# A change to a kernel

A Trainium2 kernel in raw Bass. Each change is traced through the code before it is run; then its result is given, and at the end why.

## The inputs

From the reference program:

~~~python
kernel_name = 'mk_gps_d1_gnn_r8_a14c37'
~~~

The reference program's inputs, by name, type and shape:

~~~text
x: float32 [1250, 768]
src: int32 [40000]
dst: int32 [40000]
L0_gnn_W1: float32 [768, 1024]
L0_gnn_a_src1: float32 [4, 256]
L0_gnn_a_dst1: float32 [4, 256]
L0_gnn_b1: float32 [1024]
L0_gnn_g1: float32 [1024]
L0_gnn_be1: float32 [1024]
L0_gnn_Wr1: float32 [768, 1024]
L0_gnn_br1: float32 [1024]
L0_gnn_W2: float32 [1024, 768]
L0_gnn_a_src2: float32 [1, 768]
L0_gnn_a_dst2: float32 [1, 768]
L0_gnn_b2: float32 [768]
L0_gnn_g2: float32 [768]
L0_gnn_be2: float32 [768]
L0_gnn_Wr2: float32 [1024, 768]
L0_gnn_br2: float32 [768]
L0_mix_W_qkv: float32 [768, 2304]
L0_mix_b_qkv: float32 [2304]
L0_mix_W_out: float32 [768, 768]
L0_mix_b_out: float32 [768]
L0_ffn_gate_w: float32 [768, 4]
L0_ffn_gate_b: float32 [4]
L0_ffn_gate_center: float32 [4]
L0_ffn_w1: float32 [4, 768, 384]
L0_ffn_b1: float32 [4, 384]
L0_ffn_w2: float32 [4, 384, 768]
L0_ffn_b2: float32 [4, 768]
~~~

## The kernel

This version passes the check below. Parts that the changes do not touch are left out, as marked.

~~~python
from contextlib import ExitStack
import concourse.bass as bass
from concourse import mybir
F32 = mybir.dt.float32
BF16 = mybir.dt.bfloat16
U16 = mybir.dt.uint16
I32 = mybir.dt.int32
ALU = mybir.AluOpType
ACT = mybir.ActivationFunctionType
AX_X = mybir.AxisListType.X
NEG = -1.0e30
KB = 256
N, D = 1250, 768
R = 125
T = N // R
KD = D // 128
HEADS, HID = 4, 256
# ... lines 18 to 20 left out
CH = 125
QC = 4
QUADS = EDGES // (CH * QC)
WW = 50
WINDOWS = N // WW
# ... lines 26 to 31 stand in the diff
MIX_EPS = 1e-6
class Shared:
    pass
class Chain:
    def __init__(self, eng, s):
        self.eng, self.sem, self.count = eng, s, 0
    def __call__(self, ins):
        self.count += 1
        ins.then_inc(self.sem, 1)
        self.eng.wait_ge(self.sem, self.count)
def area(m, kb, words, parts=128):
    return m.arena[0:parts, int(kb * KB):int(kb * KB) + words]
def rows_of(v, n=R):
    return v.rearrange("(o n) -> o n", o=1).broadcast_to([n, v.shape[0]])
# ... lines 46 to 49 left out
def moments(dve, link, stats, t, src, mv, done):
# ... lines 51 to 53 left out
    dve.bn_stats(stats[0:R, t % 2, 0:6], src[:, 0:half]).then_inc(link.sem, 1)
# ... lines 55 to 57 left out
def mixer_phase(nc, m, io):
    X = area(m, 0, T * D, R).rearrange("p (t c) -> p t c", t=T)
    QT = area(m, 30, KD * N).rearrange("p (k n) -> p k n", k=KD)
    K = area(m, 60, T * D, R).rearrange("p (t c) -> p t c", t=T)
    V = area(m, 120, T * D, R).rearrange("p (t c) -> p t c", t=T)
    W_SLOT = [area(m, 150 + 9 * i, KD * 384).rearrange("p (k c) -> p k c", k=KD) for i in range(2)]
    XN = [area(m, 168 + 3 * i, D, R) for i in range(2)]
    KVB = area(m, 168, KD * 256).rearrange("p (k a c) -> p k a c", k=KD, a=2)
    BROW = area(m, 174, 2 * D, R)
    BO = area(m, 180, D, R)
    TM = [area(m, 183 + 2 * i, 500) for i in range(2)]
    BD = area(m, 187, 128)
    BQ = area(m, 187.5, KD)
    XNT, ps = m.XNT, m.ps
    x_in, w_in = m.sems("x_in", T), m.sems("w_qkv_in", 2)
    b_in, const_ok = m.sem("b_in"), m.sem("const_ok")
    mv_ok, sd_ok, xn_ok, xt_ok, xnt_ok, xb_ok = (m.sem(s) for s in ("mv_ok", "sd_ok", "xn_ok", "xt_ok", "xnt_ok", "xb_ok"))
    prod_ok, prod_out, min_ok, exp_ok, phi_ok = (m.sem(s) for s in ("prod_ok", "prod_out", "min_ok", "exp_ok", "phi_ok"))
    kv_ok, kvb_ok, y_ok, yt_ok, o_ok, o_out, res_out = (
        m.sem(s) for s in ("kv_ok", "kvb_ok", "y_ok", "yt_ok", "o_ok", "o_out", "res_out"))
    dve_own = m.sem("dve_own1")
    UNITS = ([("q", s, (i, j)) for s in range(2) for i in range(3) for j in range(3)]
# ... lines 80 to 83 left out
    def unit_out(u):
        kind, s, at = UNITS[u]
# ... lines 86 to 89 left out
    with nc.Block() as block:
        @block.sync
        def _(sp):
# ... lines 93 to 96 left out
            sp.dma_start(BROW, rows_of(io.b_qkv[D:3 * D])).then_inc(b_in, 16)
            sp.dma_start(BO, rows_of(io.b_out)).then_inc(b_in, 16)
            with nc.allow_non_contiguous_dma(reason="768 words, once"):
                sp.dma_start(BQ, io.b_qkv[0:D].rearrange("(k p) -> p k", p=128)).then_inc(b_in, 16)
# ... lines 101 to 109 left out
        def _(pool):
            pool.memset(m.ident[:], 0.0).then_inc(const_ok, 1)
            pool.memset(m.ones[:], 1.0).then_inc(const_ok, 1)
# ... lines 113 to 115 left out
            pool.affine_select(out=m.ident[:], in_=m.ident[:], compare_op=ALU.not_equal, fill=1.0, base=0,
                               pattern=[[-1, 128]], channel_multiplier=1).then_inc(const_ok, 1)
# ... lines 118 to 122 left out
            pool.wait_ge(b_in, 48)
            for t in range(T):
                pool.wait_ge(xn_ok, t + 1)
                pool.tensor_tensor(X[:, t, :], X[:, t, :], BO, ALU.add).then_inc(xb_ok, 1)
# ... lines 127 to 134 left out
        def _(act):
            def copy_xt(t):
                for j in range(2):
                    act.wait_ge(xt_ok, 2 * t + j + 1)
# ... lines 139 to 141 left out
            for t in range(T):
                act.wait_ge(mv_ok, t + 1)
                act.activation(m.sd[0:R, t:t + 1], m.mv[0:R, t, 1:2], ACT.Sqrt, bias=m.eps[0:R, :]).then_inc(sd_ok, 1)
# ... lines 145 to 153 left out
        def _(dve):
            link = Chain(dve, dve_own)
            def normalise(t):
                dve.wait_ge(sd_ok, t + 1)
                link(dve.reciprocal(m.rstd[0:R, t:t + 1], m.sd[0:R, t:t + 1]))
                if t >= 2:
                    dve.wait_ge(xt_ok, 2 * (t - 1))
                dve.tensor_scalar(XN[t % 2], X[:, t, :], m.mv[0:R, t, 0:1], m.rstd[0:R, t:t + 1],
                                  ALU.subtract, ALU.mult).then_inc(xn_ok, 1)
# ... lines 163 to 168 left out
            dve.wait_ge(b_in, 48)
            def finish_phi(u):
# ... lines 171 to 173 left out
                dve.scalar_tensor_tensor(out=z, in0=z, scalar=0.0, in1=tm, op0=ALU.max, op1=ALU.add).then_inc(phi_ok, 1)
# ... lines 175 to 198 left out
            for u in range(2 * T):
                s, t = divmod(u, T)
                dve.wait_ge(o_ok, u + 1)
                part = X[:, t, 384 * s:384 * s + 384]
                dve.tensor_tensor(part, ps[0:R, 4 + u % 4, 0:384], part, ALU.add).then_inc(o_out, 1)
        @block.tensor
        def _(pe):
            pe.wait_ge(const_ok, 7)
            for t in range(T):
                pe.wait_ge(xn_ok, t + 1)
                for j in range(2):
                    if t >= 2:
                        pe.wait_ge(xnt_ok, 2 * (t - 2) + j + 1)
                    for k in range(3):
                        tr = pe.transpose(ps[:, 2 * (t % 2) + j, R * k:R * k + R],
# ... lines 214 to 216 left out
            for u, (kind, s, at) in enumerate(UNITS):
# ... lines 218 to 222 left out
                for k in range(KD):
# ... lines 224 to 228 left out
                    mm = pe.matmul(ps[0:p, u % 4, 0:w], a, b, start=k == 0, stop=k == KD - 1)
# ... lines 230 to 232 left out
            for j in range(KD):
# ... lines 234 to 238 left out
                for t in range(T):
                    mm = pe.matmul(ps[:, 4 + j % 2, 128:256], K[:, t, c], m.ones[0:R, :], start=t == 0, stop=t == T - 1)
# ... lines 241 to 249 left out
            for u in range(2 * T):
# ... lines 251 to 254 left out
                for k in range(KD):
                    mm = pe.matmul(ps[0:R, 4 + u % 4, 0:384], QT[:, k, R * t:R * t + R], W_SLOT[s][:, k, :],
                                   start=k == 0, stop=k == KD - 1)
                mm.then_inc(o_ok, 1)
class Graph:
# ... lines 260 to 286 left out
        self.hot_ok, self.hot_free, self.count_ok, self.c_ok, self.cb_ok, self.mask_ps, self.mask_ok = (
            m.sem(s) for s in ("hot_ok", "hot_free", "count_ok", "c_ok", "cb_ok", "gmask_ps", "gmask_ok"))
# ... lines 289 to 301 left out
    def pool_constants(self, pool):
        ok = self.const_ok
        pool.iota(self.WSTART, [[WW, WINDOWS]], base=0, channel_multiplier=0, allow_small_or_imprecise_dtypes=True).then_inc(ok, 1)
        pool.iota(self.QIDX, [[1, 2]], base=0, channel_multiplier=1, allow_small_or_imprecise_dtypes=True).then_inc(ok, 1)
# ... lines 306 to 309 left out
        pool.affine_select(out=self.DIAG, in_=self.DIAG, compare_op=ALU.not_equal, fill=1.0, base=-self.SHIFT,
                           pattern=[[1, self.DIAG.shape[1]]], channel_multiplier=-T).then_inc(ok, 1)
        pool.tensor_copy(self.IDB, self.m.ident[0:R, 0:R]).then_inc(ok, 1)
    def dve_keys(self, dve, link):
        EF, EA, EK, KEYS, LOHI, ps = self.EF, self.EA, self.EK, self.KEYS, self.LOHI, self.m.ps
# ... lines 315 to 342 left out
        link(dve.scalar_tensor_tensor(out=LOHI[:, 1:2], in0=LOHI[:, 0:1], scalar=1.0, in1=LOHI[:, 1:2],
                                      op0=ALU.add, op1=ALU.max))
# ... lines 345 to 358 left out
    def dve_window(self, dve, w):
        first, end = self.bounds_of(dve, w)
        with dve.Fori(first, end) as q:
            dve.reg_add(self.dve_quad, self.dve_quad, 1)
            dve.wait_ge(self.hot_free, self.dve_quad)
            off = dve.snap(self.dve_slot, min_val=0, max_val=512 * (RING - 1))
# ... lines 365 to 370 left out
    def pe_keys(self, pe):
        ps, ident, KEYS = self.m.ps, self.m.ident, self.KEYS
# ... lines 373 to 376 left out
    def pe_edges(self, pe):
        ps, ident = self.m.ps, self.m.ident
        for a in range(2):
            pe.wait_ge(self.ek_ok, a + 1)
            for k in range(QC):
                tr = pe.transpose(ps[0:CH, 2 + a, QUADS * k:QUADS * (k + 1)], self.EK[:, a, CH * k:CH * (k + 1)],
# ... lines 383 to 392 left out
    def pe_window(self, pe, w):
# ... lines 394 to 404 left out
        with pe.Fori(first, end) as q:
            off = pe.snap(self.pe_slot, min_val=0, max_val=512 * (RING - 1))
            for k in range(QC):
                pe.reg_add(self.pe_chunk, self.pe_chunk, 1)
                pe.wait_ge(self.hot_ok, self.pe_chunk)
                mm = pe.matmul(out, self.b_slot(off, k), self.key_slot(off, k), start=False, stop=False)
# ... lines 411 to 414 left out
    def pe_turn(self, pe, pair):
        pe.wait_ge(self.cb_ok, self.PER * (pair + 1))
        for half in range(2):
            for i, (t0, n) in enumerate(self.ROUNDS):
# ... lines 419 to 421 left out
                for t in range(n):
                    mm = pe.matmul(self.m.ps[0:R, 6 + at % 2, R * t:R * t + R],
# ... lines 424 to 441 left out
class Attention:
    def __init__(self, m, name, heads, width, XL, kb):
# ... lines 444 to 451 left out
        sm = area(m, kb + 19.5, 128, R)
# ... lines 453 to 456 left out
        sem = {s: m.sem(f"{name}_{s}") for s in ("score_ok", "dg_ok", "spread_ok", "asb_ok", "max_ok", "lre_ok",
# ... lines 458 to 515 left out
    def act(self, act):
        m = self.m
        def lrelu(g, t):
# ... lines 519 to 522 left out
            act.activation(self.WK[at % 4][:, 0:R * n], m.ps[0:R, 4 + 2 * (g % 2), 0:R * n], ACT.Relu,
                           bias=m.AS8[:, h, t:t + 1], scale=0.8).then_inc(self.lre_ok, 1)
# ... lines 525 to 542 left out
        link(dve.tensor_tensor_reduce(out=self.JUNK, in0=self.ASB, in1=self.m.MT[:, t, :], scale=1.0, scalar=2 * NEG,
                                      op0=ALU.subtract, op1=ALU.max, accum_out=self.MX[:, t:t + 1]))
    def dve_maxima(self, dve, link, h):
        link(dve.tensor_tensor(self.Z, self.MX, self.m.AD[:, h, :], ALU.add))
        link(dve.scalar_tensor_tensor(out=self.M, in0=self.Z, scalar=0.2, in1=self.Z, op0=ALU.mult, op1=ALU.max))
# ... lines 548 to 590 left out
    def pe(self, pe):
# ... lines 592 to 594 left out
        for g in range(self.ngroups):
# ... lines 596 to 599 left out
            for i in range(n):
# ... lines 601 to 603 left out
                for b in range(self.nb):
                    c, w = (0, self.width + 1) if self.nb == 1 else ((0, 384), (384, 385))[b]
                    bank = (tile % 2) * self.nb + b
                    for t in range(T):
                        if i == 0 and b == 0:
                            pe.wait_ge(self.p_ok, T * g + t + 1)
                        mm = pe.matmul(m.ps[0:R, bank, 0:w], self.P[g % 2][:, t, R * i:R * i + R],
# ... lines 611 to 614 left out
def gat1_phase(nc, m, io):
    XL = area(m, 130, HEADS * T * (HID + 1), R).rearrange("p (h t c) -> p h t c", h=HEADS, t=T)
    H = area(m, 90, T * HC, R).rearrange("p (t c) -> p t c", t=T)
    W_SLOT = [area(m, 60 + 6 * i, KD * HID).rearrange("p (k c) -> p k c", k=KD) for i in range(2)]
# ... lines 619 to 621 left out
    XNT, ps = m.XNT, m.ps
# ... lines 623 to 625 left out
    prod_ok, prod_out, r1_out, own = m.sem("prod1_ok"), m.sem("prod1_out"), m.sems("r1_out", 2), m.sem("dve_own3")
    UNITS = [(s, t) for s in range(2 * HEADS) for t in range(T)]
# ... lines 628 to 644 left out
    with nc.Block() as block:
        @block.sync
        def _(sp):
# ... lines 648 to 652 left out
            for i in range(2 * HEADS):
# ... lines 654 to 659 left out
                if i == 0:
                    sp.dma_start(A_ROWS[:, 0:HC], rows_of(io.a_src1.rearrange("h c -> (h c)"))).then_inc(a_in, 16)
                    sp.dma_start(A_ROWS[:, HC:2 * HC], rows_of(io.a_dst1.rearrange("h c -> (h c)"))).then_inc(a_in, 16)
# ... lines 663 to 673 left out
        def _(act):
            def copy_unit(u):
                s, t = UNITS[u]
                act.wait_ge(prod_ok, u + 1)
                if s < HEADS:
                    act.copy(XL[:, s, t, 0:HID], ps[0:R, u % 2, 0:HID]).then_inc(prod_out, 1)
                else:
                    if u >= T * HEADS + 2:
                        act.wait_ge(r1_out[u % 2], 16 * ((u - T * HEADS) // 2))
                    act.copy(ST[u % 2], ps[0:R, u % 2, 0:HID]).then_inc(prod_out, 1)
# ... lines 684 to 695 left out
        def _(dve):
            link = Chain(dve, own)
            def scores(u):
# ... lines 699 to 704 left out
                if t == T - 1:
                    dve.tensor_scalar(m.AS8[:, h, :], m.AS[:, h, :], 0.8, None, ALU.mult)
                    dve.tensor_scalar(m.AS2[:, h, :], m.AS[:, h, :], 0.2, None, ALU.mult).then_inc(att.score_ok, 1)
# ... lines 708 to 719 left out
            dve.wait_ge(graph.mask_ok, 3 * T)
            def finish(tile):
# ... lines 722 to 725 left out
                dve.tensor_scalar(H[:, t, HID * h:HID * (h + 1)], ps[0:R, tile % 2, 0:HID], att.DEN[:, 1:2], None,
                                  ALU.mult).then_inc(att.agg_out, 1)
            att.dve(dve, link, finish)
        @block.tensor
        def _(pe):
            def unit(u):
# ... lines 732 to 735 left out
                for k in range(KD):
                    mm = pe.matmul(ps[0:R, u % 2, 0:HID], XNT[:, k, R * t:R * t + R], W_SLOT[s % 2][:, k, :],
                                   start=k == 0, stop=k == KD - 1)
                mm.then_inc(prod_ok, 1)
            graph.pe_start(pe)
            for kind, i in STEPS:
                if kind == "unit":
                    unit(i)
                elif kind == "keys":
                    graph.pe_keys(pe)
                elif kind == "edges":
                    graph.pe_edges(pe)
                elif kind == "window":
                    graph.pe_window(pe, i)
                elif kind == "turn":
                    graph.pe_turn(pe, i)
                elif kind == "scores":
# ... lines 753 to 757 left out
def gat2_phase(nc, m, io):
    H = area(m, 90, T * HC, R).rearrange("p (t c) -> p t c", t=T)
    H1T = area(m, 130, KH * N).rearrange("p (k n) -> p k n", k=KH)
    ROWS = area(m, 50, 4 * HC, R)
    R1 = [area(m, 66 + 4 * i, HC, R) for i in range(2)]
    WC = 256
    NS = D // WC
    W_SLOT = [area(m, 74 + 8 * i, KH * WC).rearrange("p (k c) -> p k c", k=KH) for i in range(2)]
    ST = [area(m, 201.5 + i, WC, R) for i in range(2)]
    XL = area(m, 171, T * (D + 1), R).rearrange("p (t c) -> p t c", t=T)
# ... lines 768 to 774 stand in the diff
        m.sem(s) for s in ("hb_ok", "rb_ok", "mv1_ok", "sd1_ok", "h1_ok", "ht_ok", "h1t_ok"))
    prod_ok, prod_out, r2_out, own = m.sem("prod2_ok"), m.sem("prod2_out"), m.sems("r2_out", 2), m.sem("dve_own4")
    UNITS = [(s, t) for s in range(2 * NS) for t in range(T)]
    def row(i):
        return ROWS[:, HC * i:HC * (i + 1)]
    with nc.Block() as block:
        @block.sync
        def _(sp):
            for i, v in enumerate((io.b1, io.g1, io.be1, io.br1)):
                sp.dma_start(row(i), rows_of(v)).then_inc(row_in, 16)
            for i in range(2):
                sp.dma_start(W_SLOT[i], slab_of(io.W2, WC * i, WC)).then_inc(w_in[i], 16)
            for t in range(T):
# ... lines 788 to 793 stand in the diff
            def store_r2(i):
                for u in range(T * i, T * (i + 1)):
                    sp.wait_ge(prod_out, T * NS + u + 1)
                    sp.dma_start(m.r2_d[u % T * R:(u % T + 1) * R, WC * i:WC * (i + 1)], ST[u % 2]).then_inc(r2_out[u % 2], 16)
            for i in range(2, 2 * NS):
                if i - 2 >= NS:
                    store_r2(i - 2 - NS)
                sp.wait_ge(prod_ok, T * (i - 1))
                w = io.W2 if i < NS else io.Wr2
# ... lines 803 to 812 stand in the diff
                pool.tensor_tensor(H[:, t, :], H[:, t, :], row(0), ALU.add).then_inc(hb_ok, 1)
                pool.wait_ge(r1_in[t % 2], 16 * (t // 2 + 1))
                pool.tensor_tensor(R1[t % 2], R1[t % 2], row(3), ALU.add).then_inc(rb_ok, 1)
            pool.wait_ge(ht_ok, 2 * T)
            att.pool(pool)
        @block.scalar
        def _(act):
            def copy_h1(t):
                for j in range(2):
                    act.wait_ge(ht_ok, 2 * t + j + 1)
                    act.copy(H1T[:, 4 * j:4 * j + 4, R * t:R * t + R],
                             ps[:, 2 + 2 * (t % 2) + j, 0:4 * R].rearrange("p (k n) -> p k n", k=4)).then_inc(h1t_ok, 1)
            def deviation(t):
                act.wait_ge(mv_ok, t + 1)
                act.activation(m.sd[0:R, t:t + 1], m.mv[0:R, t, 1:2], ACT.Sqrt, bias=m.eps[0:R, :]).then_inc(sd_ok, 1)
            def projections():
                for u, (s, t) in enumerate(UNITS):
# ... lines 830 to 841 left out
                    if s < NS:
                        act.copy(XL[:, t, WC * s:WC * (s + 1)], ps[0:R, u % 2, 0:WC]).then_inc(prod_out, 1)
                    else:
                        if u >= T * NS + 2:
                            act.wait_ge(r2_out[u % 2], 16 * ((u - T * NS) // 2))
                        act.copy(ST[u % 2], ps[0:R, u % 2, 0:WC]).then_inc(prod_out, 1)
# ... lines 848 to 850 left out
        def _(dve):
            link = Chain(dve, own)
            dve.wait_ge(row_in, 64)
            def rest(t):
# ... lines 855 to 861 left out
                dve.scalar_tensor_tensor(out=h, in0=h, scalar=0.0, in1=R1[t % 2], op0=ALU.max, op1=ALU.add).then_inc(h1_ok, 1)
# ... lines 863 to 869 left out
            for t in range(T):
                dve.wait_ge(prod_out, T * (NS - 1) + t + 1)
                for i, col in ((0, m.AS), (1, m.AD)):
                    link(dve.tensor_tensor_reduce(out=TJ, in0=XL[:, t, 0:D], in1=A_ROWS[:, D * i:D * (i + 1)], scale=1.0,
                                                  scalar=0.0, op0=ALU.mult, op1=ALU.add, accum_out=col[:, 0, t:t + 1]))
            dve.tensor_scalar(m.AS8[:, 0, :], m.AS[:, 0, :], 0.8, None, ALU.mult)
            dve.tensor_scalar(m.AS2[:, 0, :], m.AS[:, 0, :], 0.2, None, ALU.mult).then_inc(att.score_ok, 1)
            def finish(t):
                b = 2 * (t % 2)
                dve.wait_ge(att.agg_ok, t + 1)
                link(dve.tensor_scalar(att.DEN[:, 0:1], ps[0:R, b + 1, 384:385], 1e-16, None, ALU.add))
                link(dve.reciprocal(att.DEN[:, 1:2], att.DEN[:, 0:1]))
                dve.tensor_scalar(H2[:, t, :].rearrange("p (j c) -> p j c", j=2), ps[0:R, b:b + 2, 0:384], att.DEN[:, 1:2],
                                  None, ALU.mult).then_inc(att.agg_out, 1)
            att.dve(dve, link, finish)
        @block.tensor
        def _(pe):
            def turn_h1(t):
                pe.wait_ge(h1_ok, t + 1)
                for j in range(2):
                    if t >= 2:
                        pe.wait_ge(h1t_ok, 2 * (t - 2) + j + 1)
                    for k in range(4):
                        tr = pe.transpose(ps[:, 2 + 2 * (t % 2) + j, R * k:R * k + R],
                                          H[:, t, (4 * j + k) * 128:(4 * j + k + 1) * 128], m.ident[0:R, 0:R])
                    tr.then_inc(ht_ok, 1)
            for u, (s, t) in enumerate(UNITS):
# ... lines 897 to 907 left out
                for k in range(KH):
                    mm = pe.matmul(ps[0:R, u % 2, 0:WC], H1T[:, k, R * t:R * t + R], W_SLOT[s % 2][:, k, :],
                                   start=k == 0, stop=k == KH - 1)
                mm.then_inc(prod_ok, 1)
            pe.wait_ge(prod_out, len(UNITS))
            pe.wait_ge(ones_ok, 1)
# ... lines 914 to 947 stand in the diff
        @block.sync
# ... lines 949 to 979 stand in the diff
                pool.tensor_tensor(H2[:, t, :], H2[:, t, :], row(0), ALU.add).then_inc(hb_ok, 1)
                pool.wait_ge(p_in[t % 2], 32 * (t // 2 + 1))
# ... lines 982 to 1018 stand in the diff
                link(dve.reciprocal(m.rstd[0:R, t:t + 1], m.sd[0:R, t:t + 1]))
                link(dve.tensor_scalar(h, h, m.mv[0:R, t, 0:1], m.rstd[0:R, t:t + 1], ALU.subtract, ALU.mult))
                link(dve.tensor_tensor(h, h, row(1), ALU.mult))
                dve.wait_ge(rr_ok, 2 * t + 3)
                dve.tensor_tensor(X1[:, t, :], h, R2[t % 2], ALU.add).then_inc(x1_ok, 1)
                dve.wait_ge(x1_ok, t + 1)
                moments(dve, link, m.wstats, t, X1[:, t, :], m.mw, mw_ok)
# ... lines 1026 to 1034 stand in the diff
                    dve.wait_ge(hb_ok, t + 1)
                    moments(dve, link, m.stats, t, H2[:, t, :], m.mv, mv_ok)
                if 1 <= t <= T:
# ... lines 1038 to 1071 stand in the diff
                    if t >= 2:
# ... lines 1073 to 1119 stand in the diff
        def sem(name):
            return ctx.enter_context(nc.semaphore(name))
        def sb(name, shape):
            return ctx.enter_context(nc.sbuf_tensor(name, shape, F32))
        m = Shared()
        m.nc = nc
        m.sem, m.sems = sem, lambda name, n: [sem(f"{name}{i}") for i in range(n)]
        m.arena = sb("arena", [128, 205 * KB])
        m.ident, m.ones, m.eps = sb("ident", [128, 128]), sb("ones", [128, 128]), sb("eps", [128, 1])
        m.stats, m.wstats = sb("stats", [128, 2, 12]), sb("wstats", [128, 2, 12])
        m.mv, m.sd, m.rstd = sb("mv", [128, T, 2]), sb("sd", [128, T]), sb("rstd", [128, T])
        m.mw, m.sw, m.rw = sb("mw", [128, T, 2]), sb("sw", [128, T]), sb("rw", [128, T])
        m.AS, m.AD, m.AS2, m.AS8 = (sb(s, [R, HEADS, T]) for s in ("scores_src", "scores_dst", "src_02", "src_08"))
        m.ps = ctx.enter_context(nc.psum_tensor("ps", [128, 8, 512], F32))
        m.XNT = area(m, 90, KD * N).rearrange("p (k n) -> p k n", k=KD)
        m.C = area(m, 0, T * N // 2, R).bitcast(U16).rearrange("p (t n) -> p t n", t=T)
# ... lines 1136 to 1141 stand in the diff
        io.W1, io.a_src1, io.a_dst1 = args["L0_gnn_W1"], args["L0_gnn_a_src1"], args["L0_gnn_a_dst1"]
        io.b1, io.g1, io.be1 = args["L0_gnn_b1"], args["L0_gnn_g1"], args["L0_gnn_be1"]
        io.Wr1, io.br1, io.W2 = args["L0_gnn_Wr1"], args["L0_gnn_br1"], args["L0_gnn_W2"]
        io.a_src2, io.a_dst2, io.b2 = args["L0_gnn_a_src2"], args["L0_gnn_a_dst2"], args["L0_gnn_b2"]
        io.g2, io.be2, io.Wr2 = args["L0_gnn_g2"], args["L0_gnn_be2"], args["L0_gnn_Wr2"]
        io.br2, io.W_qkv, io.b_qkv = args["L0_gnn_br2"], args["L0_mix_W_qkv"], args["L0_mix_b_qkv"]
        io.W_out, io.b_out, io.gate_w = args["L0_mix_W_out"], args["L0_mix_b_out"], args["L0_ffn_gate_w"]
        io.gate_b, io.gate_center, io.w1 = args["L0_ffn_gate_b"], args["L0_ffn_gate_center"], args["L0_ffn_w1"]
        io.fb1, io.w2, io.fb2 = args["L0_ffn_b1"], args["L0_ffn_w2"], args["L0_ffn_b2"]
        io.out = out
# ... lines 1152 to 1155 left out
def kernel(**inputs):
# ... lines 1157 to 1162 left out
    for name in inputs:
        a = _np.ascontiguousarray(inputs[name])
        arrays[f"in_{name}_dram"] = a
        args[name] = nc.dram_tensor(f"in_{name}_dram", a.shape, _mybir.dt.from_np(a.dtype), kind="ExternalInput").ap()
    out = nc.dram_tensor("out_0_dram", (N, D), F32, kind="ExternalOutput").ap()
# ... lines 1168 to 1170 left out
~~~

## The check

Each version is built for the chip and then run in the instruction-level simulator with its race detector on. The run must end, and the outputs must be finite and agree with the reference within bounds. A version can fail by a data race, a semaphore race, a deadlock, NaN or inf, wrong values, a read of memory that it has not written, or a refusal by the build. The simulator fills memory that was never written with NaN and refuses most reads of bytes that still belong to an earlier tile.

## Change 1, to the kernel above

~~~diff
--- before.py
+++ after.py
@@ -26,6 +26,7 @@
 RING = 4
 E_FFN, H_FFN = 4, 384
 KF = H_FFN // 128
+SLOTS = (N + E_FFN * 127) // 128
 SPANS = [(0, 500), (500, 500), (1000, 250)]
 GROUPS = [(0, 4), (4, 3), (7, 3)]
 LN_EPS = 1e-5
@@ -768,7 +769,9 @@
     A_ROWS = area(m, 114, 2 * D, R)
     TJ = area(m, 120, D, R)
     H2 = area(m, 127, T * D, R).rearrange("p (t c) -> p t c", t=T)
+    ZERO = area(m, 203.5, 384)
     ps = m.ps
+    zero_ok, zero_out = m.sem("zero_ok"), m.sem("zero_out")
     att = Attention(m, "gat2", 1, D, lambda h, t: XL[:, t, :], 90)
     row_in, r1_in, w_in, a_in, ones_ok = m.sem("row1_in"), m.sems("r1_in", 2), m.sems("w2_in", 2), m.sem("a2_in"), m.sem("xl2_ones")
     hb_ok, rb_ok, mv_ok, sd_ok, h1_ok, ht_ok, h1t_ok = (
@@ -788,6 +791,9 @@
                 if t >= 2:
                     sp.wait_ge(h1_ok, t - 1)
                 sp.dma_start(R1[t % 2], tile_rows(m.r1_d, t)).then_inc(r1_in[t % 2], 16)
+            sp.wait_ge(zero_ok, 1)
+            sp.dma_start(m.xg_d.rearrange("(p a) (b c) -> p (a b) c", p=128, b=2),
+                         ZERO.unsqueeze(1).broadcast_to([128, 2 * SLOTS, 384])).then_inc(zero_out, 16)
             sp.wait_ge(ht_ok, 2 * T)
             for i, v in enumerate((io.a_src2, io.a_dst2)):
                 sp.dma_start(A_ROWS[:, D * i:D * (i + 1)], rows_of(v.rearrange("h c -> (h c)"))).then_inc(a_in, 16)
@@ -803,10 +809,12 @@
                 sp.dma_start(W_SLOT[i % 2], slab_of(w, WC * (i % NS), WC)).then_inc(w_in[i % 2], 16)
             for i in range(NS - 2, NS):
                 store_r2(i)
+            sp.wait_ge(zero_out, 16)
             for i in range(2):
                 sp.wait_ge(r2_out[i], 16 * T * NS // 2)
         @block.gpsimd
         def _(pool):
+            pool.memset(ZERO, 0.0).then_inc(zero_ok, 1)
             pool.memset(XL[:, :, D:D + 1], 1.0).then_inc(ones_ok, 1)
             pool.wait_ge(row_in, 64)
             for t in range(T):
@@ -914,34 +922,49 @@
             att.pe(pe)
 def ffn_phase(nc, m, io):
     X1 = area(m, 0, T * D, R).rearrange("p (t c) -> p t c", t=T)
-    X2T = area(m, 30, KD * N).rearrange("p (k n) -> p k n", k=KD)
-    W1S = [area(m, 60 + 9 * i, KD * H_FFN).rearrange("p (k c) -> p k c", k=KD) for i in range(2)]
-    XN = [area(m, 78 + 3 * i, D, R) for i in range(2)]
-    MASK = area(m, 78, E_FFN * N).rearrange("p (e n) -> p e n", e=E_FFN)
+    XN = area(m, 30, T * D, R).rearrange("p (t c) -> p t c", t=T)
+    YG = XN
+    W1F = area(m, 60, E_FFN * KD * H_FFN)
+    W2F = area(m, 157, E_FFN * KF * D)
     ROWS = area(m, 98, 4 * D, R)
     R2 = [area(m, 110 + 3 * i, D, R) for i in range(2)]
     RES = [area(m, 116 + 3 * i, D, R) for i in range(2)]
     H2 = area(m, 127, T * D, R).rearrange("p (t c) -> p t c", t=T)
-    HT = area(m, 98, E_FFN * KF * N).rearrange("p (g n) -> p g n", g=E_FFN * KF)
-    W2F = area(m, 157, E_FFN * KF * D).rearrange("p (g c) -> p g c", g=E_FFN * KF)
-    B1C = area(m, 193, E_FFN * KF)
-    GW = area(m, 193.25, KD * E_FFN).rearrange("p (k e) -> p k e", k=KD)
-    GB = area(m, 193.5, 2 * E_FFN, R)
-    SC = area(m, 193.75, T * E_FFN, R).rearrange("p (t e) -> p t e", t=T)
-    OH = area(m, 194, T * E_FFN, R).rearrange("p (t e) -> p t e", t=T)
-    MXS = area(m, 194.25, 2 * T, R)
-    SEL = area(m, 194.5, E_FFN * 128, E_FFN).rearrange("p (e c) -> p e c", e=E_FFN)
-    B2F = area(m, 196.5, D, E_FFN)
-    OHT = area(m, 199.5, N, E_FFN)
+    XG = [area(m, 98 + 3 * i, D) for i in range(2)]
+    XGT = [area(m, 104 + 3 * i, D).rearrange("p (k n) -> p k n", k=KD) for i in range(2)]
+    HS = [area(m, 110 + 1.5 * i, H_FFN) for i in range(2)]
+    HST = [area(m, 113 + 1.5 * i, H_FFN).rearrange("p (k n) -> p k n", k=KF) for i in range(2)]
+    YS = [area(m, 116 + 3 * i, D) for i in range(2)]
+    sm = [area(m, 193 + i / 4, 64) for i in range(16)]
+    SC, OH, CNT, RUN, POS = (x[0:R, 0:T * E_FFN].rearrange("p (t e) -> p t e", t=T) for x in sm[0:5])
+    TOTAL, TILES, START = sm[5][0:R, 0:4], sm[5][0:R, 4:8], sm[5][0:R, 8:12]
+    BEST, TAKEN = sm[6][0:R, 0:T], sm[6][0:R, T:2 * T]
+    STEP = sm[7][0:R, 0:SLOTS]
+    FULL = sm[8][0:R, 0:T * E_FFN].rearrange("p (e k) -> p e k", e=E_FFN)
+    EXP = sm[9][0:R, 0:SLOTS]
+    EOFF = sm[10][0:1, 0:SLOTS].bitcast(I32)
+    POSI = sm[11][0:R, 0:T].bitcast(I32)
+    PIDX = sm[12][0:R, 0:2]
+    GB = sm[13][0:R, 0:2 * E_FFN]
+    SHARE = sm[15][0:E_FFN, 0:SLOTS]
+    TMP = sm[14][0:R, 0:2 * SLOTS].rearrange("p (a j) -> p a j", a=2)
+    TRI = area(m, 197, R, R)
+    GW = area(m, 197.75, KD * E_FFN).rearrange("p (k e) -> p k e", k=KD)
+    SEL = area(m, 122, SLOTS * 128, E_FFN).rearrange("p (j c) -> p j c", j=SLOTS)
+    B1F = area(m, 129, H_FFN, E_FFN)
+    B2F = area(m, 131, D, E_FFN)
+    XT = [area(m, 199 + 3 * i, KD * R).rearrange("p (k n) -> p k n", k=KD) for i in range(2)]
+    WE = KD * H_FFN
     ps = m.ps
-    row_in, p_in, w1_in, w2_in, out_d = m.sem("row2_in"), m.sems("part_in", 2), m.sems("wf1_in", 2), m.sem("wf2_in"), m.sem("out_stored")
+    row_in, gate_in, p_in, w1_in, w2_in, b_in, out_d = (
+        m.sem("row2_in"), m.sem("gate_in"), m.sems("part_in", 2), m.sem("wf1_in"), m.sem("wf2_in"), m.sem("bf_in"), m.sem("out_stored"))
     rr_ok, hb_ok, mv_ok, sd_ok, x1_ok, mw_ok, sw_ok, xn_ok, xt_ok, x2_ok = (
         m.sem(s) for s in ("rr_ok", "hb2_ok", "mv2_ok", "sd2_ok", "x1_ok", "mw_ok", "sw_ok", "xn2_ok", "xt2_ok", "x2_ok"))
-    gate_ok, oh_ok, oht_ps, oht_ok, sel_ok, mask_ps, mask_ok = (
-        m.sem(s) for s in ("gate_ok", "oh_ok", "oht_ps", "oht_ok", "sel_ok", "mask_ps", "mask_ok"))
-    up_ok, gelu_ok, ht_ok, down_ok, out_ok, own = (m.sem(s) for s in ("up_ok", "gelu_ok", "hm_ok", "down_ok", "out_ok", "dve_own5"))
-    G = E_FFN * KF
-    UP = [(g, j) for g in range(G) for j in range(3)]
+    const, gate_one, gate_ok, oh_ok, rank_ok, pos_ok, off_ok, sel_ok = (
+        m.sem(s) for s in ("route_const", "gate_one", "gate_ok", "oh_ok", "rank_ok", "pos_ok", "off_ok", "sel_ok"))
+    sent, xg_in, y_out, yg_in = m.sem("xg_sent"), m.sems("xg_in", 2), m.sems("y_out", 2), m.sem("yg_in")
+    gt_ps, gt_ok, up_ok, gelu_ok, hst_ps, hst_ok, down_ok, ys_ok, out_ok, own = (
+        m.sem(s) for s in ("gt_ps", "gt_ok", "up_ok", "gelu_ok", "hst_ps", "hst_ok", "down_ok", "ys_ok", "out_ok", "dve_own5"))
     def row(i):
         return ROWS[:, D * i:D * (i + 1)]
     with nc.Block() as block:
@@ -949,31 +972,41 @@
         def _(sp):
             for i, v in enumerate((io.b2, io.g2, io.be2, io.br2)):
                 sp.dma_start(row(i), rows_of(v)).then_inc(row_in, 16)
-            sp.dma_start(GW, io.gate_w.rearrange("(k p) e -> p k e", p=128)).then_inc(row_in, 16)
-            sp.dma_start(GB[:, 0:E_FFN], rows_of(io.gate_b)).then_inc(row_in, 16)
-            sp.dma_start(GB[:, E_FFN:2 * E_FFN], rows_of(io.gate_center)).then_inc(row_in, 16)
-            sp.dma_start(B2F, io.fb2).then_inc(row_in, 16)
-            with nc.allow_non_contiguous_dma(reason="1536 words, once"):
-                sp.dma_start(B1C, io.fb1.rearrange("e (k p) -> p (e k)", p=128)).then_inc(row_in, 16)
-            for e in range(2):
-                sp.dma_start(W1S[e], io.w1[e].rearrange("(k p) c -> p k c", p=128)).then_inc(w1_in[e], 16)
             for t in range(T):
                 if t >= 2:
                     sp.wait_ge(x1_ok, t - 1)
                 sp.dma_start(R2[t % 2], tile_rows(m.r2_d, t)).then_inc(p_in[t % 2], 16)
                 sp.dma_start(RES[t % 2], tile_rows(m.res_d, t)).then_inc(p_in[t % 2], 16)
-            for e in range(E_FFN):
-                sp.dma_start(W2F[:, KF * e:KF * (e + 1), :], io.w2[e].rearrange("(k p) c -> p k c", p=128)).then_inc(w2_in, 16)
-            for e in range(2, E_FFN):
-                sp.wait_ge(up_ok, 3 * KF * (e - 1))
-                sp.dma_start(W1S[e % 2], io.w1[e].rearrange("(k p) c -> p k c", p=128)).then_inc(w1_in[e % 2], 16)
-            for t in range(T):
-                sp.wait_ge(out_ok, T + t + 1)
+                if t == 1:
+                    sp.dma_start(GW, io.gate_w.rearrange("(k p) e -> p k e", p=128)).then_inc(gate_in, 16)
+                    sp.dma_start(GB[:, 0:E_FFN], rows_of(io.gate_b)).then_inc(gate_in, 16)
+                    sp.dma_start(GB[:, E_FFN:2 * E_FFN], rows_of(io.gate_center)).then_inc(gate_in, 16)
+            sp.wait_ge(x1_ok, T)
+            sp.dma_start(B1F, io.fb1).then_inc(b_in, 16)
+            sp.dma_start(B2F, io.fb2).then_inc(b_in, 16)
+            sp.wait_ge(sent, 16 * T)
+            for j in range(SLOTS + 1):
+                if j < SLOTS:
+                    if j >= 2:
+                        sp.wait_ge(gt_ps, 2 * (j - 1))
+                    sp.dma_start(XG[j % 2], m.xg_d[128 * j:128 * (j + 1), :]).then_inc(xg_in[j % 2], 16)
+                if j >= 1:
+                    i = j - 1
+                    sp.wait_ge(ys_ok, 2 * (i + 1))
+                    sp.dma_start(m.y_d[128 * i:128 * (i + 1), :], YS[i % 2]).then_inc(y_out[i % 2], 16)
+            for i in range(2):
+                sp.wait_ge(y_out[i], 16 * ((SLOTS + 1 - i) // 2))
+            for t in range(T):
+                sp.wait_ge(out_ok, t + 1)
                 sp.dma_start(tile_rows(io.out, t), X1[:, t, :]).then_inc(out_d, 16)
             sp.wait_ge(out_d, 16 * T)
         @block.gpsimd
         def _(pool):
-            pool.wait_ge(row_in, 16 * 9)
+            pool.iota(STEP, [[1, SLOTS]], base=0, channel_multiplier=0, allow_small_or_imprecise_dtypes=True).then_inc(const, 1)
+            pool.iota(PIDX, [[1, 2]], base=0, channel_multiplier=1, allow_small_or_imprecise_dtypes=True).then_inc(const, 1)
+            pool.affine_select(out=TRI, in_=m.ones[0:R, 0:R], compare_op=ALU.is_gt, fill=0.0, base=0,
+                               pattern=[[1, R]], channel_multiplier=-1).then_inc(const, 1)
+            pool.wait_ge(row_in, 16 * 4)
             pool.tensor_tensor(row(3), row(3), row(2), ALU.add).then_inc(rr_ok, 1)
             pool.wait_ge(rr_ok, 1)
             for t in range(T):
@@ -982,37 +1015,51 @@
                 pool.tensor_tensor(R2[t % 2], R2[t % 2], RES[t % 2], ALU.add).then_inc(rr_ok, 1)
                 pool.wait_ge(rr_ok, 2 * t + 2)
                 pool.tensor_tensor(R2[t % 2], R2[t % 2], row(3), ALU.add).then_inc(rr_ok, 1)
+            pool.wait_ge(pos_ok, 1)
+            for t in range(T):
+                pool.indirect_dma_start(m.xg_d, bass.IndirectOffsetOnAxis(ap=POSI[:, t:t + 1], axis=0), XN[:, t, :], None)\
+                    .then_inc(sent, 16)
+            for i in range(2):
+                pool.wait_ge(y_out[i], 16 * ((SLOTS + 1 - i) // 2))
+            for t in range(T):
+                pool.indirect_dma_start(YG[:, t, :], None, m.y_d, bass.IndirectOffsetOnAxis(ap=POSI[:, t:t + 1], axis=0))\
+                    .then_inc(yg_in, 16)
         @block.scalar
         def _(act):
             def copy_x2(t):
                 for j in range(2):
                     act.wait_ge(xt_ok, 2 * t + j + 1)
-                    act.copy(X2T[:, 3 * j:3 * j + 3, R * t:R * t + R],
+                    act.copy(XT[t % 2][:, 3 * j:3 * j + 3, :],
                              ps[:, 2 * (t % 2) + j, 0:3 * R].rearrange("p (k n) -> p k n", k=3)).then_inc(x2_ok, 1)
             for t in range(T + 1):
                 if t < T:
                     act.wait_ge(mv_ok, t + 1)
                     act.activation(m.sd[0:R, t:t + 1], m.mv[0:R, t, 1:2], ACT.Sqrt, bias=m.eps[0:R, :]).then_inc(sd_ok, 1)
+                if t < E_FFN:
+                    act.dma_start(W1F[:, WE * t:WE * (t + 1)].rearrange("p (k c) -> p k c", k=KD),
+                                  io.w1[t].rearrange("(k p) c -> p k c", p=128)).then_inc(w1_in, 16)
+                elif t < 2 * E_FFN:
+                    act.dma_start(W2F[:, WE * (t - E_FFN):WE * (t - E_FFN + 1)].rearrange("p (k c) -> p k c", k=KF),
+                                  io.w2[t - E_FFN].rearrange("(k p) c -> p k c", p=128)).then_inc(w2_in, 16)
                 if t >= 1:
                     act.wait_ge(mw_ok, t)
                     act.activation(m.sw[0:R, t - 1:t], m.mw[0:R, t - 1, 1:2], ACT.Sqrt, bias=m.eps[0:R, :]).then_inc(sw_ok, 1)
                 if t >= 2:
                     copy_x2(t - 2)
             copy_x2(T - 1)
-            for i in range(3 * E_FFN):
-                e, (c, w) = i // 3, SPANS[i % 3]
-                act.wait_ge(mask_ps, i + 1)
-                act.copy(MASK[:, e, c:c + w], ps[:, i % 2, 0:w]).then_inc(mask_ok, 1)
-            for u, (g, j) in enumerate(UP):
-                c, w = SPANS[j]
-                act.wait_ge(up_ok, u + 1)
-                act.activation(HT[:, g, c:c + w], ps[:, 2 + u % 2, 0:w], ACT.Gelu, bias=B1C[:, g:g + 1]).then_inc(gelu_ok, 1)
+            for j in range(SLOTS):
+                for i in range(2):
+                    act.wait_ge(gt_ps, 2 * j + i + 1)
+                    act.copy(XGT[j % 2][:, 3 * i:3 * i + 3, :],
+                             ps[:, i, 0:384].rearrange("p (k n) -> p k n", k=3)).then_inc(gt_ok, 1)
+                act.wait_ge(up_ok, j + 1)
+                if j >= 2:
+                    act.wait_ge(hst_ps, j - 1)
+                act.activation(HS[j % 2], ps[:, 3, 0:H_FFN], ACT.Gelu).then_inc(gelu_ok, 1)
         @block.vector
         def _(dve):
             link = Chain(dve, own)
-            dve.wait_ge(row_in, 16 * 9)
-            for e in range(E_FFN):
-                dve.tensor_scalar(SEL[:, e, :], m.ones[0:E_FFN, :], m.ident[0:E_FFN, e:e + 1], None, ALU.mult).then_inc(sel_ok, 1)
+            dve.wait_ge(row_in, 16 * 4)
             def x1_tile(t):
                 h = H2[:, t, :]
                 dve.wait_ge(sd_ok, t + 1)
@@ -1026,9 +1073,7 @@
             def xn_tile(t):
                 dve.wait_ge(sw_ok, t + 1)
                 link(dve.reciprocal(m.rw[0:R, t:t + 1], m.sw[0:R, t:t + 1]))
-                if t >= 2:
-                    dve.wait_ge(xt_ok, 2 * (t - 1))
-                dve.tensor_scalar(XN[t % 2], X1[:, t, :], m.mw[0:R, t, 0:1], m.rw[0:R, t:t + 1], ALU.subtract,
+                dve.tensor_scalar(XN[:, t, :], X1[:, t, :], m.mw[0:R, t, 0:1], m.rw[0:R, t:t + 1], ALU.subtract,
                                   ALU.mult).then_inc(xn_ok, 1)
             for t in range(T + 2):
                 if t < T:
@@ -1038,34 +1083,66 @@
                     x1_tile(t - 1)
                 if t >= 2:
                     xn_tile(t - 2)
+            dve.wait_ge(gate_in, 48)
             link(dve.tensor_tensor(GB[:, 0:E_FFN], GB[:, 0:E_FFN], GB[:, E_FFN:2 * E_FFN], ALU.subtract))
             dve.wait_ge(gate_ok, 1)
             link(dve.tensor_tensor(SC, ps[0:R, 4, 0:T * E_FFN].rearrange("p (t e) -> p t e", t=T),
                                    GB[:, 0:E_FFN].unsqueeze(1).broadcast_to([R, T, E_FFN]), ALU.add))
-            best, taken = MXS[:, 0:T], MXS[:, T:2 * T]
-            link(dve.tensor_reduce(best, SC, AX_X, ALU.max))
-            link(dve.tensor_tensor(SC, SC, best.unsqueeze(2).broadcast_to([R, T, E_FFN]), ALU.is_equal))
-            link(dve.tensor_copy(taken, SC[:, :, 0]))
+            link(dve.tensor_reduce(BEST, SC, AX_X, ALU.max))
+            link(dve.tensor_tensor(SC, SC, BEST.unsqueeze(2).broadcast_to([R, T, E_FFN]), ALU.is_equal))
+            link(dve.tensor_copy(TAKEN, SC[:, :, 0]))
             link(dve.tensor_copy(OH[:, :, 0], SC[:, :, 0]))
             for e in range(1, E_FFN):
-                link(dve.tensor_tensor(OH[:, :, e], taken, SC[:, :, e], ALU.is_lt))
-                link(dve.tensor_tensor(taken, taken, SC[:, :, e], ALU.max))
+                link(dve.tensor_tensor(OH[:, :, e], TAKEN, SC[:, :, e], ALU.is_lt))
+                link(dve.tensor_tensor(TAKEN, TAKEN, SC[:, :, e], ALU.max))
             dve.engine_nop().then_inc(oh_ok, 1)
-            for j, (c, w) in enumerate(SPANS):
-                dve.wait_ge(oht_ps, j + 1)
-                dve.tensor_copy(OHT[:, c:c + w], ps[0:E_FFN, 5 + j, 0:w]).then_inc(oht_ok, 1)
-            dve.wait_ge(mask_ok, 3 * E_FFN)
-            for u, (g, j) in enumerate(UP):
-                c, w = SPANS[j]
-                dve.wait_ge(gelu_ok, u + 1)
-                dve.tensor_tensor(HT[:, g, c:c + w], HT[:, g, c:c + w], MASK[:, g // KF, c:c + w], ALU.mult).then_inc(ht_ok, 1)
-            for u in range(2 * T):
-                s, t = divmod(u, T)
-                part = X1[:, t, 384 * s:384 * s + 384]
-                dve.wait_ge(down_ok, u + 1)
-                dve.tensor_tensor(part, ps[0:R, 4 + u % 4, 0:384], part, ALU.add).then_inc(out_ok, 1)
+            dve.wait_ge(rank_ok, 1)
+            link(dve.tensor_copy(CNT, ps[0:R, 5, 64:64 + T * E_FFN].rearrange("p (t e) -> p t e", t=T)))
+            link(dve.tensor_scalar(RUN[:, 0, :], CNT[:, 0, :], 0.0, None, ALU.mult))
+            for t in range(1, T):
+                link(dve.tensor_tensor(RUN[:, t, :], RUN[:, t - 1, :], CNT[:, t - 1, :], ALU.add))
+            link(dve.tensor_tensor(TOTAL, RUN[:, T - 1, :], CNT[:, T - 1, :], ALU.add))
+            dve.wait_ge(const, 3)
+            link(dve.tensor_scalar(BEST, STEP[:, 0:T], 128.0, None, ALU.mult))
+            link(dve.tensor_tensor(FULL, TOTAL.unsqueeze(2).broadcast_to([R, E_FFN, T]),
+                                   BEST.unsqueeze(1).broadcast_to([R, E_FFN, T]), ALU.is_gt))
+            link(dve.tensor_reduce(TILES, FULL, AX_X, ALU.add))
+            link(dve.tensor_scalar(START[:, 0:1], TILES[:, 0:1], 0.0, None, ALU.mult))
+            for e in range(1, E_FFN):
+                link(dve.tensor_tensor(START[:, e:e + 1], START[:, e - 1:e], TILES[:, e - 1:e], ALU.add))
+            link(dve.tensor_scalar(TAKEN[:, 0:E_FFN], START, 128.0, None, ALU.mult))
+            link(dve.tensor_tensor(RUN, RUN, TAKEN[:, 0:E_FFN].unsqueeze(1).broadcast_to([R, T, E_FFN]), ALU.add))
+            link(dve.tensor_tensor(POS, RUN, ps[0:R, 5, 0:T * E_FFN].rearrange("p (t e) -> p t e", t=T), ALU.add))
+            link(dve.tensor_tensor(POS, POS, OH, ALU.mult))
+            link(dve.tensor_reduce(BEST, POS, AX_X, ALU.add))
+            dve.tensor_copy(POSI, BEST).then_inc(pos_ok, 1)
+            link(dve.tensor_scalar(EXP, STEP, START[:, 1:2], None, ALU.is_ge))
+            for e in range(2, E_FFN):
+                link(dve.tensor_scalar(TMP[:, 0, :], STEP, START[:, e:e + 1], None, ALU.is_ge))
+                link(dve.tensor_tensor(EXP, EXP, TMP[:, 0, :], ALU.add))
+            dve.tensor_scalar(EOFF, EXP[0:1, :], float(WE), None, ALU.mult).then_inc(off_ok, 1)
+            link(dve.tensor_scalar(SHARE, EXP[0:E_FFN, :], PIDX[0:E_FFN, 0:1], None, ALU.is_equal))
+            dve.wait_ge(x1_ok, T)
+            dve.tensor_copy(SEL, SHARE.unsqueeze(2).broadcast_to([E_FFN, SLOTS, 128])).then_inc(sel_ok, 1)
+            for j in range(SLOTS):
+                dve.wait_ge(hst_ps, j + 1)
+                dve.tensor_copy(HST[j % 2], ps[:, 2, 0:H_FFN].rearrange("p (k n) -> p k n", k=KF)).then_inc(hst_ok, 1)
+                for i in range(2):
+                    dve.wait_ge(down_ok, 2 * j + i + 1)
+                    if j >= 2:
+                        dve.wait_ge(y_out[j % 2], 16 * (j // 2))
+                    dve.tensor_copy(YS[j % 2][:, 384 * i:384 * i + 384], ps[:, 4 + 2 * (j % 2) + i, 0:384]).then_inc(ys_ok, 1)
+            for t in range(T):
+                dve.wait_ge(yg_in, 16 * (t + 1))
+                dve.tensor_tensor(X1[:, t, :], X1[:, t, :], YG[:, t, :], ALU.add).then_inc(out_ok, 1)
         @block.tensor
         def _(pe):
+            def gate(t):
+                pe.wait_ge(x2_ok, 2 * t + 2)
+                for k in range(KD):
+                    mm = pe.matmul(ps[0:R, 4, E_FFN * t:E_FFN * (t + 1)], XT[t % 2][:, k, :], GW[:, k, :],
+                                   start=k == 0, stop=k == KD - 1)
+                return mm
             for t in range(T):
                 pe.wait_ge(xn_ok, t + 1)
                 for j in range(2):
@@ -1073,47 +1150,62 @@
                         pe.wait_ge(x2_ok, 2 * (t - 2) + j + 1)
                     for k in range(3):
                         tr = pe.transpose(ps[:, 2 * (t % 2) + j, R * k:R * k + R],
-                                          XN[t % 2][:, (3 * j + k) * 128:(3 * j + k + 1) * 128], m.ident[0:R, 0:R])
+                                          XN[:, t, (3 * j + k) * 128:(3 * j + k + 1) * 128], m.ident[0:R, 0:R])
                     tr.then_inc(xt_ok, 1)
-            pe.wait_ge(row_in, 16 * 9)
-            for t in range(T):
-                pe.wait_ge(x2_ok, 2 * t + 2)
-                for k in range(KD):
-                    mm = pe.matmul(ps[0:R, 4, E_FFN * t:E_FFN * (t + 1)], X2T[:, k, R * t:R * t + R], GW[:, k, :],
-                                   start=k == 0, stop=k == KD - 1)
-            mm.then_inc(gate_ok, 1)
+                if t == 0:
+                    pe.wait_ge(gate_in, 48)
+                else:
+                    gate(t - 1).then_inc(gate_one, 1)
+            gate(T - 1).then_inc(gate_ok, 1)
             pe.wait_ge(oh_ok, 1)
-            for j, (c, w) in enumerate(SPANS):
-                for i in range(w // R):
-                    tr = pe.transpose(ps[0:E_FFN, 5 + j, R * i:R * i + R], OH[:, c // R + i, :], m.ident[0:R, 0:R])
-                tr.then_inc(oht_ps, 1)
-            pe.wait_ge(oht_ok, 3)
-            pe.wait_ge(sel_ok, E_FFN)
-            for i in range(3 * E_FFN):
-                e, (c, w) = i // 3, SPANS[i % 3]
-                if i >= 2:
-                    pe.wait_ge(mask_ok, i - 1)
-                pe.matmul(ps[:, i % 2, 0:w], SEL[:, e, :], OHT[:, c:c + w], start=True, stop=True).then_inc(mask_ps, 1)
-            for u, (g, j) in enumerate(UP):
-                e, f, (c, w) = g // KF, g % KF, SPANS[j]
-                pe.wait_ge(w1_in[e % 2], 16 * (e // 2 + 1))
-                if u >= 2:
-                    pe.wait_ge(gelu_ok, u - 1)
-                for k in range(KD):
-                    mm = pe.matmul(ps[:, 2 + u % 2, 0:w], W1S[e % 2][:, k, 128 * f:128 * f + 128], X2T[:, k, c:c + w],
-                                   start=k == 0, stop=k == KD - 1)
-                mm.then_inc(up_ok, 1)
-            pe.wait_ge(ht_ok, len(UP))
+            pe.wait_ge(const, 3)
+            pe.matmul(ps[0:R, 5, 0:T * E_FFN], TRI, OH.rearrange("p t e -> p (t e)"), start=True, stop=True)
+            pe.matmul(ps[0:R, 5, 64:64 + T * E_FFN], m.ones[0:R, 0:R], OH.rearrange("p t e -> p (t e)"), start=True, stop=True)\
+              .then_inc(rank_ok, 1)
+            pe.wait_ge(off_ok, 1)
+            pe.wait_ge(sel_ok, 1)
+            pe.wait_ge(b_in, 32)
+            pe.wait_ge(w1_in, 16 * E_FFN)
             pe.wait_ge(w2_in, 16 * E_FFN)
-            for u in range(2 * T):
-                s, t = divmod(u, T)
-                if u >= 4:
-                    pe.wait_ge(out_ok, u - 3)
-                for g in range(G):
-                    pe.matmul(ps[0:R, 4 + u % 4, 0:384], HT[:, g, R * t:R * t + R], W2F[:, g, 384 * s:384 * s + 384],
-                              start=g == 0, stop=False)
-                pe.matmul(ps[0:R, 4 + u % 4, 0:384], OHT[:, R * t:R * t + R], B2F[:, 384 * s:384 * s + 384],
-                          start=False, stop=True).then_inc(down_ok, 1)
+            off = None
+            for j in range(SLOTS + 1):
+                before = off
+                if j < SLOTS:
+                    off = pe.value_load(EOFF[0:1, j:j + 1], min_val=0, max_val=(E_FFN - 1) * WE)
+                    pe.wait_ge(xg_in[j % 2], 16 * (j // 2 + 1))
+                    for i in range(2):
+                        if j >= 1:
+                            pe.wait_ge(gt_ok, 2 * (j - 1) + i + 1)
+                        for k in range(3):
+                            tr = pe.transpose(ps[:, i, 128 * k:128 * (k + 1)], XG[j % 2][:, (3 * i + k) * 128:(3 * i + k + 1) * 128],
+                                              m.ident[:])
+                        tr.then_inc(gt_ps, 1)
+                if j >= 1:
+                    i = j - 1
+                    pe.wait_ge(gelu_ok, i + 1)
+                    if i >= 1:
+                        pe.wait_ge(hst_ok, i)
+                    for k in range(KF):
+                        tr = pe.transpose(ps[:, 2, 128 * k:128 * (k + 1)], HS[i % 2][:, 128 * k:128 * (k + 1)], m.ident[:])
+                    tr.then_inc(hst_ps, 1)
+                if j < SLOTS:
+                    pe.wait_ge(gt_ok, 2 * (j + 1))
+                    for k in range(KD):
+                        pe.matmul(ps[:, 3, 0:H_FFN], XGT[j % 2][:, k, :], W1F[:, H_FFN * k:H_FFN * (k + 1) + (E_FFN - 1) * WE][:, bass.ds(off, H_FFN)],
+                                  start=k == 0, stop=False)
+                    pe.matmul(ps[:, 3, 0:H_FFN], SEL[:, j, :], B1F, start=False, stop=True).then_inc(up_ok, 1)
+                if j >= 1:
+                    i = j - 1
+                    pe.wait_ge(hst_ok, i + 1)
+                    for h in range(2):
+                        out = ps[:, 4 + 2 * (i % 2) + h, 0:384]
+                        if i >= 2:
+                            pe.wait_ge(ys_ok, 2 * (i - 2) + h + 1)
+                        for k in range(KF):
+                            c = D * k + 384 * h
+                            pe.matmul(out, HST[i % 2][:, k, :], W2F[:, c:c + 384 + (E_FFN - 1) * WE][:, bass.ds(before, 384)],
+                                      start=k == 0, stop=False)
+                        pe.matmul(out, SEL[:, i, :], B2F[:, 384 * h:384 * h + 384], start=False, stop=True).then_inc(down_ok, 1)
 def gps_block(nc, args, out):
     ctx = ExitStack()
     with ctx:
@@ -1136,6 +1228,8 @@
         m.MT = area(m, 24.5, T * N // 2, R).bitcast(BF16).rearrange("p (t n) -> p t n", t=T)
         m.res_d = nc.dram_tensor("res_scratch", (N, D), F32, kind="Internal").ap()
         m.r1_d = nc.dram_tensor("r1_scratch", (N, HC), F32, kind="Internal").ap()
+        m.xg_d = nc.dram_tensor("xg_scratch", (128 * SLOTS, D), F32, kind="Internal").ap()
+        m.y_d = nc.dram_tensor("y_scratch", (128 * SLOTS, D), F32, kind="Internal").ap()
         m.r2_d = nc.dram_tensor("r2_scratch", (N, D), F32, kind="Internal").ap()
         io = Shared()
         io.x, io.src, io.dst = args["x"], args["src"], args["dst"]
~~~

### Trace

1. The diff, hunk by hunk.
 - `SLOTS = (1250 + 508) // 128` = 13.
 - gat2: `ZERO` at KiB 203.5 (384 words), `zero_ok`, `zero_out`, a DMA that fills `m.xg_d`, a wait on `zero_out`, a pool memset.
 - ffn areas: `XN`/`YG` at 30, `W1F` at 60, `W2F` at 157, `XG`, `XGT`, `HS`, `HST`, `YS` over 98 to 122, `SEL` at 122, `B1F`, `B2F`, `sm` at 193 to 197, `TRI`, `GW`, `XT` at 199.
 - sp: gate loads at `t == 1`, biases, slot loads and stores, output stores.
 - pool: iotas, `TRI`, scatter on `sent`, gather on `yg_in`.
 - act: weight DMAs, `XT` copies, `XGT` copies, Gelu.
 - dve: routing arithmetic, `SEL`, `HST`, `YS`, final add.
 - pe: gate products in bank 4, ranks in bank 5, slot loop in banks 0 to 7.
 - Two DRAM scratch tensors of 1664 x 768.

2. Zero fill. `ST` ends at 203.5 and `XL` at 171 + 7690/256 = 201.04, so `ZERO` covers 203.5 to 205, exactly the arena end of 205*KB words. The destination view is 128 x 26 x 384 (a = 13, b = 2), matching `[128, 2 * SLOTS, 384]`. The memset is the pool's first instruction, so `sp.wait_ge(zero_ok, 1)` cannot block. `sp.wait_ge(zero_out, 16)` ends it before the scatter phase. The padding rows are therefore zero, not NaN.

3. Space in ffn, in KiB: X1 0–30, XN 30–60, W1F 9216 words 60–96, ROWS 98–110, R2 110–116, RES 116–122, H2 127–157, W2F 157–193, sm 193–197, TRI 197–197.49, GW from 197.75, XT 199–201.93 and 202–204.93. In bytes the last end is 202*1024 + 3000 = 209848, below 209920.
 SEL is 1664 words, 122–128.5, so it overlaps H2, as do B1F and B2F. H2's last read is in the X1 add that increments `x1_ok`; both `sp.wait_ge(x1_ok, T)` and dve's `wait_ge(x1_ok, T)` stand before those writes.
 XG and XGT over ROWS come after `sent`, which follows `pos_ok`, past every row use.

4. The x1/xn pipeline. The wait on `xt_ok` before writing XN is gone; is a slot reused? XN now has ten tiles, so none is. XT[t%2] is rewritten by `copy_x2(t)` after `xt_ok` of tile t; PE issues `gate(t-2)` before those transposes, and the Trainium skill's TensorE page says matmuls start and complete in program order, so its reads are finished.
 Deadlock trial: PE at t=1 needs `x2_ok` 2 from act iteration 2, which needs `mv_ok` 3 and `mw_ok` 2; dve no longer waits for PE there. `gate_in` 48 comes at sp's t=1 without a wait before it. No cycle.

5. Routing. TRI keeps 1 where column > partition, so the first product gives exclusive ranks, the second the counts. These two groups in bank 5 run one after the other on disjoint columns, and clearing bits leaves data intact.
 TILES counts k in 0..9 with total > 128k, enough for 1250 tokens; the sum of tiles is at most 13. POS = run + 128*start + rank, masked by the one-hot, so positions are unique. `EOFF` = expert * 2304; KD*H_FFN = KF*D = 2304, so one offset serves both weights. The largest slices end at 2304+6912 = 9216 and 1920+384+6912 = 9216, inside both areas.

6. The slot loop. First trip j=0: load XG[0], transposes into banks 0 and 1, XGT copies, up product in bank 3. At j=1 the hidden transposes wait `gelu_ok` 1, so bank 3 is read before `up` 1; down 0 goes to banks 4 and 5, whose gate and rank reads precede `off_ok`.
 Middle j=6: sp waits `gt_ps` 10, so tiles 0..4 are read before XG[0] is replaced; dve waits `y_out[0]` 48, three stores (0, 2, 4), before YS[0]. Bank 4 at i=6 waits `ys_ok` 9, tile 4's first half. HS at j=6 waits `hst_ps` 5.
 Last j=13: only the tail of tile 12; sp waits `ys_ok` 26. Load j is always issued before sp waits for store j-1, so the loop does not lock.

7. Are the counters of that loop unambiguous? XG loads with equal parity are separated by `gt_ps`, whose transposes already waited for the previous load; YS stores are separated by dve's `y_out` wait. Each such semaphore has one DMA in flight. `sent`, `gate_in`, `b_in`, `w1_in` and `w2_in` have several, but every reader waits for the complete total: 160, 48, 32, 64, 64. These close.

8. The gather. Pool issues ten `indirect_dma_start(YG[:, t, :], ...)` back to back, all with `.then_inc(yg_in, 16)` and no wait between. dve does `dve.wait_ge(yg_in, 16 * (t + 1))` and reads `YG[:, t, :]`.
 Take t=0: the threshold is 16, while up to ten DMAs may contribute +1 per engine. If fifteen engines finished gather 0 and one finished gather 1 early, the count is 16 and gather 0 has not landed. Does being on one queue help? The skill's DMA page says nothing orders DMAs across the 16 engines, and it names this very case: two DMAs in flight on one semaphore let a cumulative wait pass early, with one semaphore per in-flight slot as the rule. Only t=9, with 160, is certain.

9. Could something else order them? Pool's waits on `y_out` come before all ten gathers; between them stands nothing. Other buffers follow the rule (`x_in` has T semaphores, `xg_in` and `y_out` two); `yg_in` does not. YG overwriting XN is itself ordered: `sent` complete, then loads, then `y_out`.

10. Legality. Engine operands: pool touches SBUF and DRAM only; POS takes one PSUM input; act's DMAs are plain. Register handling of `value_load` is in no printed line, so no verdict rests on it.

11. Weighing: the arithmetic, banks and space hold up; the one open place is `yg_in`, where partial totals can be met by increments of different gathers. The ambiguity exists on every schedule as a semaphore fault, and stale reads of YG would follow from it. The forecast is a semaphore race, with some doubt whether gathers on one queue are modelled as ordered.

Verdict before the run: it fails with a semaphore race (chance of passing: 22 in 100).

### Result

The version failed with a semaphore race.

~~~text
SemaphoreRace: DVE (I-13733) waits for semaphore $236 yg_in >= 16, which can be met by Pool (I-13083) (incremented it to 16) and also by Pool (I-13110) (incremented it to 160): on hardware the wait may pass after either.
~~~

## Trying a fix

Step 8 found this: DVE's `yg_in >= 16` (I-13733) is its `t = 0` threshold, while the Pool gathers carry the count to 16 (I-13083) and 160 (I-13110). The wait must count every gather in flight; `16 * T` does, with no extra semaphores.

~~~diff
--- before.py
+++ after.py
@@ -1133,6 +1133,6 @@
                         dve.wait_ge(y_out[j % 2], 16 * (j // 2))
                     dve.tensor_copy(YS[j % 2][:, 384 * i:384 * i + 384], ps[:, 4 + 2 * (j % 2) + i, 0:384]).then_inc(ys_ok, 1)
-            for t in range(T):
-                dve.wait_ge(yg_in, 16 * (t + 1))
+            dve.wait_ge(yg_in, 16 * T)
+            for t in range(T):
                 dve.tensor_tensor(X1[:, t, :], X1[:, t, :], YG[:, t, :], ALU.add).then_inc(out_ok, 1)
         @block.tensor
~~~

Ten gathers add 160 in all, so a wait for 160 leaves no uncounted increment and covers every `YG` tile. Pool's gathers wait only for `y_out`, whose last stores need no final add, so no deadlock arises. `sent` already uses the same complete total. No semaphore or space is added. What remains is that the race report hid a wrong value or a data race in the routing or the slot loop. Chance of passing: 84 in 100.

The patched version passed the check.

The pass confirms that a single wait for 160 removes the race and that it hid no second failure; the patched version was not run on a chip. The patch cures the fault but gives up overlap: tile 0's add waits for gather 9. "The wait must count every gather in flight" is too strong: a semaphore per gather would also do. "wait only for `y_out`" is false: Pool passes `pool.wait_ge(pos_ok, 1)` first.

## Why change 1 failed

The rule is in the Trainium skill's DMA page: for a DMA issued from GpSimd, each of the 16 engines posts one of the 16 increments, nothing orders DMAs across the 16 engines, and only the complete total says that all data has landed. Before the change the last add read PSUM behind `down_ok`, raised by the tensor engine, so no DMA count guarded it.

A chip would be exposed too: the page reports stale partitions observed on trn2 from this sharing.

The trace in hindsight. Step 8 decided it, and step 9 added that nothing stands between the gathers.

The result settles the doubt in step 11, "whether gathers on one queue are modelled as ordered": one queue is not enough, since a DMA's packets may be spread over engines that nothing orders. Step 10 left `value_load` open as unprinted. The patched version passes with that line unchanged, so the check has no objection there.

To carry over. When a change issues several DMAs back to back on one semaphore, check whether any reader waits for less than their full total. Such a wait is safe only if every increment it does not count is ordered after the wait or after the increments it counts; if not, either make the reader wait for the full total or give each DMA in flight its own semaphore, even when all are issued from one queue.
